# A change to a kernel

A Trainium2 kernel in raw Bass. Each change is traced through the code before it is run; then its result is given, and at the end why.

## The inputs

From the reference program:

~~~python
kernel_name = 'mk_pixart_resid_d4_seqx_r8_2682c3'
~~~

The reference program's inputs, by name, type and shape:

~~~text
x: float32 [2, 512, 128]
ctx_1024: float32 [2, 77, 128]
cond_1024: float32 [2, 128]
mask_BxS_bf0: bool [2, 512]
mask_BxS2_bf0: bool [2, 77]
L0_xcond_W_att: float32 [256, 128]
L0_xcond_V_att: float32 [128, 1]
L0_xcond_Wi: float32 [256, 384]
L0_xcond_Uh: float32 [128, 384]
L0_xcond_b: float32 [384]
L0_ffn_ws1: float32 [128, 128]
L0_ffn_bs1: float32 [128]
L0_ffn_ws2: float32 [128, 128]
L0_ffn_bs2: float32 [128]
L0_ffn_We1: float32 [31, 128, 128]
L0_ffn_Be1: float32 [31, 128]
L0_ffn_We2: float32 [31, 128, 128]
L0_ffn_Be2: float32 [31, 128]
L0_ffn_Wr: float32 [128, 31]
L0_ffn_br: float32 [31]
L1_xcond_n1_w: float32 [6, 256, 128]
L1_xcond_n1_b: float32 [6, 256]
L1_xcond_n2_w: float32 [6, 256, 128]
L1_xcond_n2_b: float32 [6, 256]
L1_xcond_n3_w: float32 [6, 256, 128]
L1_xcond_n3_b: float32 [6, 256]
L1_xcond_qkv_w: float32 [6, 384, 128]
L1_xcond_so_w: float32 [6, 128, 128]
L1_xcond_cq_w: float32 [6, 128, 128]
L1_xcond_ck_w: float32 [6, 128, 128]
L1_xcond_cv_w: float32 [6, 128, 128]
L1_xcond_co_w: float32 [6, 128, 128]
L1_xcond_f1_w: float32 [6, 512, 128]
L1_xcond_f1_b: float32 [6, 512]
L1_xcond_f2_w: float32 [6, 128, 512]
L1_xcond_f2_b: float32 [6, 128]
L1_ffn_w1: float32 [512, 128]
L1_ffn_b1: float32 [512]
L1_ffn_w2: float32 [128, 512]
L1_ffn_b2: float32 [128]
L2_xcond_q_mu: float32 [1, 1, 128]
L2_xcond_q_logsig: float32 [1, 1, 128]
L2_xcond_lnkv_g: float32 [128]
L2_xcond_lnkv_b: float32 [128]
L2_xcond_lnq_g: float32 [128]
L2_xcond_lnq_b: float32 [128]
L2_xcond_lnm_g: float32 [128]
L2_xcond_lnm_b: float32 [128]
L2_xcond_lnp_g: float32 [128]
L2_xcond_lnp_b: float32 [128]
L2_xcond_wk: float32 [128, 128]
L2_xcond_bk: float32 [128]
L2_xcond_wv: float32 [128, 128]
L2_xcond_bv: float32 [128]
L2_xcond_wq: float32 [128, 128]
L2_xcond_bq: float32 [128]
L2_xcond_wu: float32 [128, 128]
L2_xcond_bu: float32 [128]
L2_xcond_w1: float32 [128, 128]
L2_xcond_b1: float32 [128]
L2_xcond_w2: float32 [128, 128]
L2_xcond_b2: float32 [128]
L2_ffn_gate_w: float32 [128, 64]
L2_ffn_shared_gate_w: float32 [128, 1]
L2_ffn_shared_gate_up_w: float32 [128, 512]
L2_ffn_shared_down_w: float32 [256, 128]
L2_ffn_expert_gate_up_w: float32 [64, 128, 128]
L2_ffn_expert_down_w: float32 [64, 64, 128]
L3_xcond_attn1_wq: float32 [128, 1024]
L3_xcond_attn1_wk: float32 [128, 1024]
L3_xcond_attn1_wv: float32 [128, 1024]
L3_xcond_attn1_wo: float32 [1024, 128]
L3_xcond_attn1_bo: float32 [128]
L3_xcond_attn2_wq: float32 [128, 1024]
L3_xcond_attn2_wk: float32 [128, 1024]
L3_xcond_attn2_wv: float32 [128, 1024]
L3_xcond_attn2_wo: float32 [1024, 128]
L3_xcond_attn2_bo: float32 [128]
L3_xcond_ff_w1: float32 [128, 1024]
L3_xcond_ff_b1: float32 [1024]
L3_xcond_ff_w2: float32 [512, 128]
L3_xcond_ff_b2: float32 [128]
L3_xcond_norm1_w: float32 [128, 256]
L3_xcond_norm1_b: float32 [256]
L3_xcond_norm2_w: float32 [128, 256]
L3_xcond_norm2_b: float32 [256]
L3_xcond_norm3_w: float32 [128, 256]
L3_xcond_norm3_b: float32 [256]
L3_ffn_gate_w: float32 [8, 128]
L3_ffn_gate_b: float32 [8]
L3_ffn_w1: float32 [8, 128, 512]
L3_ffn_b1: float32 [8, 512]
L3_ffn_w2: float32 [8, 512, 128]
L3_ffn_b2: float32 [8, 128]
~~~

## The kernel

This version passes the check below. Parts that the changes do not touch are left out, as marked.

~~~python
import math
from collections import namedtuple
from contextlib import ExitStack, contextmanager
from itertools import chain
import numpy as np
import concourse.bass as bass
from concourse import mybir
F32 = mybir.dt.float32
BF16 = mybir.dt.bfloat16
U8 = mybir.dt.uint8
ALU = mybir.AluOpType
ACT = mybir.ActivationFunctionType
AX = mybir.AxisListType
P = 128
B, T, D = 2, 512, 128
NT = B * T // P
TPB = T // P
S = 77
EPS = 1e-5
KEEP_WARM = 1
SMALL = [("ident", 128), ("w_att_h", 128), ("w_att_e", 128), ("v_rep", 128), ("wi_x", 384), ("wi_c", 384),
# ... lines 22 to 34 left out
ROWS = [("br0", 31), ("f_b1", 512), ("f_b2", 128), ("bu", 128), ("s_b2", 128), ("lnp_g", 128), ("lnp_b", 128),
        ("xcls", 256), ("bo1", 128), ("bo2", 128), ("ffb2", 128), ("gb3", 8), ("l1f2b", 6 * 128)]
def offsets(layout):
    out, at = {}, 0
# ... lines 39 to 43 left out
    at, n = offsets(layout)[0][name]
# ... lines 45 to 57 left out
def sbuf(ctx, nc, name, shape, dt=F32):
    return ctx.enter_context(nc.sbuf_tensor(nc.get_next_instruction_name() + name, shape, dt))
# ... lines 60 to 133 left out
def recurrence(nc, k, small, nT, hist):
# ... lines 135 to 137 left out
    with ExitStack() as ctx:
# ... lines 139 to 146 left out
        total, inv, rh, hh, half, zc, zh = v2.values()
# ... lines 148 to 177 left out
        with stage(nc, "h_ready att_ps tanh_done scores exp_done u_ps inv_done rec rh_done half_done "
# ... lines 179 to 182 left out
            def _(e):
# ... lines 184 to 187 left out
                for n, (t, b) in enumerate(units):
# ... lines 189 to 194 left out
                    e.matmul(row[:, R * wide:(R + 1) * wide], uh[:, R * P:(R + 1) * P], now, start=True, stop=True,
                             skip_group_check=True)
                    e.wait_ge(s.tanh_done, n + 1)
                    e.matmul(sco[b][:, 0:S], v_rep, tanh_s[:, b, :], start=True, stop=True).then_inc(s.scores, 1)
                    e.matmul(row[:, Z * wide:(Z + 1) * wide], uh[:, Z * P:(Z + 1) * P], now, start=True, stop=True,
                             skip_group_check=True).then_inc(s.u_ps, 1)
# ... lines 201 to 342 left out
def experts(nc, k, nT, acc, gates, blocks, b2x, func):
    with ExitStack() as ctx:
# ... lines 345 to 350 left out
        with stage(nc, "turned gt biased summed up act down " + " ".join(f"load{u}" for u in range(EU))) as (block, s):
# ... lines 352 to 362 left out
            def _(e):
# ... lines 364 to 366 left out
                for i in range(NT):
                    mm = e.matmul(tile(down[1], i), gT[:, i * P:(i + 1) * P], b2x, start=(i % TPB == 0), stop=True,
                                  skip_group_check=True)
# ... lines 370 to 416 left out
def gated_experts(nc, k, nT, acc, gates, blocks):
    with ExitStack() as ctx:
# ... lines 419 to 431 left out
        with stage(nc, "gate up act hidden down summed " + " ".join(f"load{u}" for u in range(GU))) as (block, s):
# ... lines 433 to 445 left out
            def _(e):
# ... lines 447 to 455 left out
                def pair(n, u, following):
                    if following:
                        hidden(n + 1, (u + 1) % GU, True)
                    for b in range(B):
                        e.wait_ge(s.hidden, 2 * n + (b + 1))
                        e.wait_ge(s.summed, 16 * n + (8 * b + 8))
                        for i in range(TPB * b, TPB * (b + 1)):
                            for x in range(2):
                                mm = e.matmul(tile(down[x], i), hid[u % 2][64 * x:64 * x + 64, i * P:(i + 1) * P],
                                              w[u][64 * x:64 * x + 64, 2 * P:3 * P], start=(i % TPB == 0), stop=True,
                                              skip_group_check=True)
                        mm.then_inc(s.down, 1)
# ... lines 468 to 480 left out
            def _(e):
# ... lines 482 to 487 left out
                def pair(n, u, following):
                    if following:
                        hidden(n + 1, (u + 1) % 2)
                    for b in range(B):
                        e.wait_ge(s.down, 2 * n + (b + 1))
                        for x in range(2):
                            for i in range(TPB * b, TPB * (b + 1)):
                                e.wait_ge(s.summed, 16 * n + (8 * b + 4 * x + i % TPB + (13 if x else 5)))
                                column = 2 * n + x
                                e.scalar_tensor_tensor(acc[:, i, :], tile(down[x], i),
                                                       gates[:, i, column:column + 1] if isinstance(n, int) else
                                                       gates[:, i, bass.ds(column, 1)],
                                                       acc[:, i, :], ALU.mult, ALU.add).then_inc(s.summed, 1)
# ... lines 501 to 505 left out
NH = 16
# ... lines 507 to 512 left out
def project_out(nc, k, w, src, acc, rows=None):
# ... lines 514 to 550 left out
def weave(turns, **streams):
    first, layer, count, last = turns
# ... lines 553 to 640 left out
def transformer(nc, k, small, z, ctxT, own_dram, layers, masks, rows, small_dram):
    with ExitStack() as ctx:
# ... lines 643 to 649 left out
        at = offsets(SMALL)[0]["w_att_h"][0]
# ... lines 651 to 655 left out
        V = sbuf(ctx, nc, "V", [P, NT, NH, 32])
        cV = sbuf(ctx, nc, "cV", [P, B, NH, 32])
        identb = sbuf(ctx, nc, "identb", [P, P], BF16)
        shift = sbuf(ctx, nc, "shift", [P, NT])
        nmax = sbuf(ctx, nc, "nmax", [P, HG, TPB, 4])
        nmax2 = sbuf(ctx, nc, "nmax2", [P, HG, TPB, 4, 2], BF16)
        mrow = sbuf(ctx, nc, "mrow", [8, HG, T], BF16)
        prob = sbuf(ctx, nc, "prob", [P, 2, 4, T])
        o = sbuf(ctx, nc, "o", [P, HG, T])
        wide = sbuf(ctx, nc, "wide", [P, 2, T])
        inv = sbuf(ctx, nc, "inv", [P, T])
# ... lines 667 to 684 left out
        with stage(nc, "load mods filled zeroed ones bias sent own made done raised") as (block, s):
            @block.sync
            def _(e):
# ... lines 688 to 701 left out
                at = offsets(SMALL)[0]["cos"][0]
# ... lines 703 to 757 left out
        norm = {name: n for n, name in enumerate(norms)}
# ... lines 759 to 767 left out
        with stage(nc, "full0 full1 full2 full3 full4 full5 full6 full7 free0 free1 free2 free3 free4 free5 free6 free7 "
# ... lines 769 to 788 left out
            def values(a, n):
                return 4, 5 * a + n
# ... lines 791 to 793 left out
            def _(e):
                def turn(U):
# ... lines 796 to 802 left out
                def maxima(a):
                    c = a % B
                    for m in range(HG):
                        U = HG * a + m
                        for n in range(4 * TPB):
# ... lines 808 to 816 left out
                            e.matmul(k.ps[:, b, :], qS[0:ROWS_QK, c, 4 * m + j, i * P:(i + 1) * P],
                                     kS[0:ROWS_QK, c, 4 * m + j, :], start=True, stop=True,
                                     skip_group_check=True).then_inc(full[b], 1)
# ... lines 820 to 822 left out
                def attend(a):
# ... lines 824 to 838 left out
                    for t in range(HG * TPB):
                        n, x = divmod(t, TPB)
                        tau = 16 * a + t
                        for j in range(4):
# ... lines 843 to 850 left out
                            e.matmul(k.ps[:, b, :], kS[0:ROWS_ALL, c, 4 * n + j, x * P:(x + 1) * P],
                                     qS[0:ROWS_ALL, c, 4 * n + j, :], start=True, stop=True,
                                     skip_group_check=True).then_inc(full[b], 1)
# ... lines 854 to 867 left out
                def rest(r):
# ... lines 869 to 890 left out
                    if r >= B:
# ... lines 892 to 907 left out
                        for g in range(HG):
                            for i in range(TPB):
# ... lines 910 to 917 left out
                                for j in range(4):
                                    mm = e.matmul(k.ps[:, b, j * S:(j + 1) * S],
                                                  qS[0:ROWS_QK, c, 4 * g + j, i * P:(i + 1) * P],
                                                  cS[0:ROWS_QK, c, 4 * g + j, :], start=(j == 0), stop=True,
                                                  skip_group_check=True)
# ... lines 923 to 926 left out
                        for g in range(HG):
                            for j in range(4):
# ... lines 929 to 932 left out
                                e.matmul(k.ps[0:S, b, :], cS[0:ROWS_ALL, c, 4 * g + j, :],
                                         qS[0:ROWS_ALL, c, 4 * g + j, :], start=True, stop=True,
                                         skip_group_check=True).then_inc(full[b], 1)
# ... lines 936 to 967 left out
                        for i in range(TPB):
                            e.matmul(k.ps[:, use[0], i * P:(i + 1) * P], k.ones[0:1, 0:P], f2b[:, l, :], start=(i == 0), stop=False,
                                     skip_group_check=True)
# ... lines 971 to 1114 left out
            def _(e):
                def maxima(a):
                    for U in range(HG * a, HG * (a + 1)):
                        for n in range(4 * TPB):
# ... lines 1119 to 1123 left out
                            e.tensor_reduce(nmax[:, U % HG, i, j:j + 1], k.ps[:, use[0], :], AX.X, ALU.max,
                                            negate=True).then_inc(free[use[0]], 1)
# ... lines 1126 to 1133 left out
                def attend(a):
                    mine = z[:, TPB * (a % B):TPB * (a % B + 1), :]
                    for n in range(HG):
                        U = HG * a + n
# ... lines 1138 to 1158 left out
                def rest(r):
                    c, l = r % B, (r - B) // B
                    half = slice(TPB * c, TPB * (c + 1))
# ... lines 1162 to 1273 left out
            def _(e):
                def attend(a):
                    U = HG * a
# ... lines 1277 to 1290 left out
                def rest(r):
                    c, nl = r % B, r // B
                    half = slice(TPB * c, TPB * (c + 1))
                    N = HG * (r - B)
                    def root(name):
                        e.wait_ge(s.var, norm[r, name] + 1)
                        e.tensor_tensor(k.rstd[:, half], k.var[:, half], k.mhalf[:, half], ALU.pow).then_inc(s.rstd, 1)
# ... lines 1298 to 1364 left out
            def _(e):
# ... lines 1366 to 1373 left out
                def rest(r):
                    c, l, nl = r % B, (r - B) // B, r // B
                    def store(name, n, m, which, spots):
# ... lines 1377 to 1381 left out
                        e.dma_start(dst, part3[:, n, which, 0:m].unsqueeze(1).to_broadcast(dst.shape)).then_inc(jstored[spot], 16)
# ... lines 1383 to 1431 left out
def add_stream(nc, x, z):
    with stage(nc, "added") as (block, s):
        @block.vector
        def _(e):
            e.tensor_tensor(x[:], x[:], z[:], ALU.add).then_inc(s.added, 1)
ROUND = 12582912.0
F1 = 512
def quantized_net(nc, k, x, w1T, w2T, rows):
    b1, b2 = part(rows, ROWS, "f_b1"), part(rows, ROWS, "f_b2")
    with ExitStack() as ctx:
# ... lines 1442 to 1457 left out
        sc = sbuf(ctx, nc, "sc", [P, NT])
        back = sbuf(ctx, nc, "back", [P, NT])
        identb = sbuf(ctx, nc, "identb", [P, P], BF16)
        psb = k.psb
        with stage(nc, "load abs total step") as (block, s):
# ... lines 1463 to 1467 left out
            def _(e):
                e.wait_ge(s.abs, 2)
                e.matmul(k.ps[:, 0, 0:2], k.ones, wsum[:], start=True, stop=True).then_inc(s.total, 1)
            @block.vector
            def _(e):
# ... lines 1473 to 1478 left out
                e.tensor_reduce(wsum[:, 0:1], w1[:], AX.X, ALU.add, apply_absolute_value=True).then_inc(s.abs, 1)
                e.tensor_reduce(wsum[:, 1:2], w2[:], AX.XY, ALU.add, apply_absolute_value=True).then_inc(s.abs, 1)
# ... lines 1481 to 1488 left out
        def quantize(src, dst, width, n):
            with stage(nc, "sq maxed eps rstd amax step norm") as (block, s):
# ... lines 1491 to 1501 left out
                def _(e):
# ... lines 1503 to 1510 left out
                    for i in range(NT):
                        e.tensor_scalar(src[:, i, :], src[:, i, :], k.rstd[:, i:i + 1], None, ALU.mult).then_inc(s.norm, 1)
                    e.wait_ge(s.norm, NT)
# ... lines 1514 to 1518 left out
                    for i in range(NT):
                        e.tensor_scalar(src[:, i, :], src[:, i, :], sc[:, i:i + 1], ROUND, ALU.mult, ALU.add).then_inc(s.norm, 1)
                    e.wait_ge(s.norm, 2 * NT)
                    for i in range(NT):
                        e.tensor_scalar(dst[:, i, :], src[:, i, :], ROUND, 127.0, ALU.subtract, ALU.min).then_inc(s.norm, 1)
# ... lines 1524 to 1528 left out
        with stage(nc, "turned kept made scaled biased act") as (block, s):
            @block.tensor
            def _(e):
                e_b = lambda i: psb[:, i // 4, (i % 4) * P:(i % 4 + 1) * P]
                for i in range(NT):
                    e.transpose(e_b(i), xq[:, i, :], identb[:]).then_inc(s.turned, 1)
# ... lines 1535 to 1540 left out
            def _(e):
                for b in range(B):
                    e.wait_ge(s.turned, TPB * (b + 1))
                    e.activation(xqT[:, b * T:(b + 1) * T], psb[:, b, 0:T], ACT.Copy).then_inc(s.kept, 1)
# ... lines 1545 to 1554 left out
        with stage(nc, "turned kept made scaled summed") as (block, s):
            units = [(c, b) for c in range(4) for b in range(B)]
            @block.tensor
            def _(e):
                for n, (c, b) in enumerate(units):
                    if n >= 4:
                        e.wait_ge(s.kept, n - 3)
                    for i in range(TPB):
                        mm = e.transpose(psb[:, n % 4, i * P:(i + 1) * P], hq[:, TPB * b + i, c * P:(c + 1) * P], identb[:])
                    mm.then_inc(s.turned, 1)
                e.wait_ge(s.kept, 8)
                for i in range(NT):
                    for c in range(4):
                        mm = e.matmul(k.ps[:, 4 + i // TPB, (i % TPB) * P:(i % TPB + 1) * P], hqT[:, c, i * P:(i + 1) * P],
                                      w2q[:, c, :], start=(i % TPB == 0 and c == 0), stop=(c == 3), skip_group_check=True)
                mm.then_inc(s.made, 1)
            @block.scalar
            def _(e):
                for n, (c, b) in enumerate(units):
                    e.wait_ge(s.turned, n + 1)
                    e.activation(hqT[:, c, b * T:(b + 1) * T], psb[:, n % 4, 0:T], ACT.Copy).then_inc(s.kept, 1)
# ... lines 1576 to 1583 left out
def slots(nc, k, small, x, noise_T, ctx_tok, weights, rows):
    R = lambda n: part(rows, ROWS, n)
    with ExitStack() as ctx:
# ... lines 1587 to 1601 left out
        at = sbuf(ctx, nc, "at", [P, B, T])
# ... lines 1603 to 1607 left out
        both = sbuf(ctx, nc, "both", [P, B, D])
# ... lines 1609 to 1614 left out
        with stage(nc, "step var rstd turned kept kmade vmade kkept vumade sig") as (block, s):
# ... lines 1616 to 1639 left out
            def _(e):
# ... lines 1641 to 1648 left out
                for b in range(B):
                    mm = e.matmul(k.ps[0:S, 4, b * D:(b + 1) * D], vT[:, b * S:(b + 1) * S], W("wu"), start=(b == 0),
                                  stop=True, skip_group_check=True)
# ... lines 1652 to 1675 left out
        pair = lambda v: [v, v]
        with nc.Fori(0, 3):
            layer_norm(nc, k, sl, sT, pair(W("lnq_g")), pair(W("lnq_b")))
            with stage(nc, "qmade qkept logits step exps upd inv") as (block, s):
                @block.tensor
                def _(e):
                    for b in range(B):
                        e.matmul(k.ps[:, b, :], W("wq"), sT[:, b * T:(b + 1) * T], start=True, stop=True).then_inc(s.qmade, 1)
                    for b in range(B):
                        e.wait_ge(s.qkept, b + 1)
                        e.matmul(k.ps[0:S, 2 + b, :], kc[:, b * S:(b + 1) * S], qT[:, b * T:(b + 1) * T], start=True,
                                 stop=True).then_inc(s.logits, 1)
                    for b in range(B):
                        e.wait_ge(s.step, 3 * B + b + 1)
                        for i in range(TPB):
                            mm = e.matmul(k.ps[:, 4 + 2 * b + i // 2, (i % 2) * 256:(i % 2) * 256 + D + 1],
                                          at[0:S, b, i * P:(i + 1) * P], vu[0:S, b, :], start=(i % 2 == 0), stop=True,
                                          skip_group_check=True)
                        mm.then_inc(s.upd, 1)
                @block.scalar
                def _(e):
                    for b in range(B):
                        e.wait_ge(s.qmade, b + 1)
                        e.activation(qT[:, b * T:(b + 1) * T], k.ps[:, b, :], ACT.Identity, bias=W("bq")).then_inc(s.qkept, 1)
                    for b in range(B):
                        e.wait_ge(s.step, 2 * b + 2)
                        e.activation(at[0:S, b, :], k.ps[0:S, 2 + b, :], ACT.Exp, scale=math.sqrt(D), bias=mx[0:S, b:b + 1],
                                     accum_out=sm[0:S, b:b + 1]).then_inc(s.exps, 1)
                @block.vector
                def _(e):
                    for b in range(B):
                        e.wait_ge(s.logits, b + 1)
                        e.tensor_reduce(iv[0:S, b:b + 1], k.ps[0:S, 2 + b, :], AX.X, ALU.max).then_inc(s.step, 1)
                        e.wait_ge(s.step, 2 * b + 1)
                        e.tensor_scalar(mx[0:S, b:b + 1], iv[0:S, b:b + 1], -math.sqrt(D), None, ALU.mult).then_inc(s.step, 1)
                    for b in range(B):
                        e.wait_ge(s.exps, b + 1)
                        e.reciprocal(iv[0:S, b:b + 1], sm[0:S, b:b + 1]).then_inc(s.step, 1)
                    for b in range(B):
                        e.wait_ge(s.step, 2 * B + b + 1)
                        e.tensor_scalar(at[0:S, b, :], at[0:S, b, :], iv[0:S, b:b + 1], 1e-8, ALU.mult, ALU.add).then_inc(s.step, 1)
                    for b in range(B):
                        e.wait_ge(s.upd, b + 1)
                        ps = k.ps[:, 4 + 2 * b:6 + 2 * b, :].rearrange("p c (i d) -> p (c i) d", i=2)
                        e.reciprocal(ic[:, TPB * b:TPB * (b + 1)].unsqueeze(2), ps[:, :, D:D + 1]).then_inc(s.inv, 1)
                        e.wait_ge(s.inv, 10 * b + 1)
                        for i in range(TPB):
                            n = TPB * b + i
                            e.scalar_tensor_tensor(sl[:, n, :], ps[:, i, 0:D], ic[:, n:n + 1], sl[:, n, :], ALU.mult,
                                                   ALU.add).then_inc(s.inv, 1)
                        e.wait_ge(s.inv, 10 * b + 5)
                        for i in range(TPB):
                            n = TPB * b + i
                            e.tensor_tensor(sl[:, n, :], sl[:, n, :], R("bu"), ALU.add).then_inc(s.inv, 1)
                        e.wait_ge(s.inv, 10 * b + 9)
                        e.memset(up[:, 0, 0:1], 0.0).then_inc(s.inv, 1)
            layer_norm(nc, k, sl, sT, pair(W("lnm_g")), pair(W("lnm_b")))
            hidden_layer(nc, k, [W("w1")], [W("b1")], sT, [hid[:]], ACT.Gelu)
            project_out(nc, k, [W("w2")], [hid[:]], sl)
            with stage(nc, "step stats aggr var rstd norm out") as (block, s):
                @block.vector
                def _(e):
                    for b in range(B):
                        a = sl[:, TPB * b:TPB * (b + 1), :]
                        e.tensor_tensor(a, a, both[:, b, :].unsqueeze(1).to_broadcast([P, TPB, D]), ALU.add).then_inc(s.step, 1)
                    for i in range(NT):
                        e.wait_ge(s.step, i // TPB + 1)
                        e.bn_stats(k.st[:, i, :], sl[:, i, :]).then_inc(s.stats, 1)
                    for i in range(NT):
                        e.wait_ge(s.stats, i + 1)
                        e.bn_aggr(k.mv[:, i, :], k.st[:, i, :]).then_inc(s.aggr, 1)
                    e.wait_ge(s.aggr, NT)
                    e.tensor_scalar(k.var[:], k.mv[:, :, 1], EPS, None, ALU.add).then_inc(s.var, 1)
                    e.wait_ge(s.rstd, 1)
                    for i in range(NT):
                        e.tensor_scalar(sl[:, i, :], sl[:, i, :], k.mv[:, i, 0:1], k.rstd[:, i:i + 1],
                                        ALU.subtract, ALU.mult).then_inc(s.norm, 1)
                    e.wait_ge(s.norm, NT)
                    wide = lambda n: R(n).unsqueeze(1).to_broadcast([P, NT, D])
                    e.tensor_tensor(sl[:], sl[:], wide("lnp_g"), ALU.mult).then_inc(s.out, 1)
                    e.wait_ge(s.out, 1)
                    e.tensor_tensor(sl[:], sl[:], wide("lnp_b"), ALU.add).then_inc(s.out, 1)
                @block.gpsimd
                def _(e):
                    e.wait_ge(s.var, 1)
                    e.tensor_tensor(k.rstd[:], k.var[:], k.mhalf[:], ALU.pow).then_inc(s.rstd, 1)
        add_stream(nc, x, sl)
NH3, DH3 = 16, 64
def attention3(nc, k, srcT, keysT, keys, w_qkv, wo, bo, x):
    nk = len(keys[0])
# ... lines 1766 to 1786 stand in the diff
                e.dma_start(wos[:], wo.rearrange("(c p) n -> p c n", p=P)).then_inc(s.load, 16)
                e.wait_ge(s.load, 16)
# ... lines 1789 to 1803 stand in the diff
                for n in range(NP3 - 2, NP3):
                    G = b * NP3 + n
                    pair(G, n, n % 2, b, None if G == LAST else ((n + 1) % NP3, b + (n + 1) // NP3))
        first = lambda G: isinstance(G, int) and G == 0
        early = lambda G: isinstance(G, int) and G < 2
        with stage(nc, "load0 load1 qk qkept vmade vkept mps mred high split turned rows sc prob av added sums inv "
                       "norm") as (block, s):
            @block.sync
            def _(e):
                for u in range(2):
                    e.dma_start(w[u][:], w_qkv[u]).then_inc((s.load0, s.load1)[u], 16)
                for b in range(B):
                    with e.Fori(1 - b, NP3 // 2) as turn:
                        for u in range(2):
                            e.wait_ge(s.vmade, turn * 2 + (u + b * NP3 - 1))
                            e.dma_start(w[u][:], w_qkv[turn * 2 + u]).then_inc((s.load0, s.load1)[u], 16)
            @block.tensor
            def _(e):
                def project(G, u, b):
# ... lines 1823 to 1856 stand in the diff
                def pair(G, n, u, b, following):
                    if following:
                        b1 = following[1]
                        e.wait_ge((s.load0, s.load1)[1 - u], (G - u) * 8 + 16 * (u + 1))
                        project(G + 1, 1 - u, b1)
                    def weigh(x_):
# ... lines 1863 to 1925 stand in the diff
                def pair(G, n, u, b, following):
                    if following:
                        keep_qk(G + 1, 1 - u)
                    for x_, (_, cnt) in enumerate(keys[b]):
                        slot = x_ % 2 if nk > 1 else u
                        for a in range(2):
                            e.wait_ge(s.sc, G * (2 * nk) + (2 * x_ + a + 1))
                            if a == 0 and not (first(G) and (x_ < 2 or nk == 1)) and not (nk == 1 and early(G)):
                                e.wait_ge(s.av, G * nk + (x_ - 1))
                                if nk > 1:
                                    e.wait_ge(s.added, G * (nk - 1) + (1 if x_ >= 2 else x_ - 1))
                                else:
# ... lines 1938 to 1971 stand in the diff
                    def pair(G, n, u, b, following):
                        for x_ in range(1, nk):
                            e.wait_ge(s.prob, G * (2 * nk) + (2 * x_ + 2))
                            if x_ == 1:
                                if not first(G):
                                    e.wait_ge(s.sums, G)
                                e.tensor_tensor(psum_keys[:], prob[:, 0], prob[:, 1], ALU.add).then_inc(s.added, 1)
                            else:
                                e.wait_ge(s.added, G * (nk - 1) + (x_ - 1))
                                e.tensor_tensor(psum_keys[:], psum_keys[:], prob[:, x_ % 2], ALU.add).then_inc(s.added, 1)
                    run_pairs(e, pair)
        project_out(nc, k, [wos[:, c, :] for c in range(NP3)], [oT[:, c, :] for c in range(NP3)], x, bo)
def glu_net(nc, k, nT, w, x, rows):
    W = lambda n: part(w, CROSS3, n)
    units = [(c, b) for c in range(4) for b in range(B)]
    with ExitStack() as ctx:
        g = sbuf(ctx, nc, "g", [P, 4, B * T])
        hid = sbuf(ctx, nc, "hid", [P, 4, B * T])
        with stage(nc, "made act out") as (block, s):
            @block.tensor
            def _(e):
                for n, (c, b) in enumerate(units):
                    if n >= 4:
                        e.wait_ge(s.out, n - 3)
                    v = 2 * (n % 4)
                    e.matmul(k.ps[:, v, :], W("fw1")[:, 512 + c * P:512 + (c + 1) * P], nT[:, b * T:(b + 1) * T], start=True, stop=True)
                    e.matmul(k.ps[:, v + 1, :], W("fw1")[:, c * P:(c + 1) * P], nT[:, b * T:(b + 1) * T], start=True,
                             stop=True).then_inc(s.made, 1)
            @block.scalar
            def _(e):
                for n, (c, b) in enumerate(units):
                    e.wait_ge(s.made, n + 1)
# ... lines 2004 to 2006 left out
            def _(e):
                for n, (c, b) in enumerate(units):
# ... lines 2009 to 2011 left out
        project_out(nc, k, [W("fw2")[:, c * P:(c + 1) * P] for c in range(4)], [hid[:, c, :] for c in range(4)], x,
                    part(rows, ROWS, "ffb2"))
def model(nc, A, out):
    with ExitStack() as ctx:
        k = Shared()
        small = sbuf(ctx, nc, "small", [P, sum(n for _, n in SMALL)])
        rows = sbuf(ctx, nc, "rows", [P, sum(n for _, n in ROWS[:-1])])
# ... lines 2019 to 2030 left out
        ps = ctx.enter_context(nc.psum_tensor("ps", [P, 8, 512], F32))
        k.ps = ps[:]
        k.psb = ps[:].bitcast(BF16)
        g_ = lambda n: part(small, SMALL, n)
        R = lambda n: part(rows, ROWS, n)
        k.ident, k.tri, k.ones, k.cos, k.sin, k.condT = (g_(n) for n in "ident tri ones cos sin condT".split())
        with stage(nc, "load half") as (block, s):
            @block.sync
            def _(e):
                e.dma_start(x[:], A["x"].rearrange("(i p) d -> p i d", p=P)).then_inc(s.load, 16)
                e.dma_start(small[:], A["small"]).then_inc(s.load, 16)
                e.dma_start(rows[:], A["rows"].to_broadcast([P, rows.shape[1]])).then_inc(s.load, 16)
# ... lines 2043 to 2045 left out
            def _(e):
                e.memset(k.mhalf[:], -0.5).then_inc(s.half, 1)
# ... lines 2048 to 2064 left out
        quantized_net(nc, k, x, A["qw1"], A["qw2"], rows)
        layer_norm(nc, k, x, nT)
        slots(nc, k, small, x, nT[:], ctx_tok, A["slot"], rows)
# ... lines 2068 to 2071 left out
        with ExitStack() as c:
# ... lines 2073 to 2088 left out
            glu_net(nc, k, nT, w, z, rows)
        add_stream(nc, x, z)
        layer_norm(nc, k, x, nT)
        with ExitStack() as c:
            g8 = sbuf(c, nc, "g8", [P, NT, 8])
            router(nc, k, nT, g_("wr3"), 8, 1, g8, bias=R("gb3"), capacity=160)
            with stage(nc, "spread") as (block, s):
                @block.vector
                def _(e):
                    e.tensor_copy(gates[:, :, 0:32].rearrange("p i (x c) -> p i x c", c=4),
                                  g8[:].unsqueeze(3).to_broadcast([P, NT, 8, 4])).then_inc(s.spread, 1)
# ... lines 2100 to 2105 left out
def laid_out(a):
    f = np.float32
    z = lambda *s: np.zeros(s, f)
    def pack(layout, parts):
        out = z(P, sum(n for _, n in layout))
        at = 0
        for name, n in layout:
            v = parts[name]
            assert v.shape[1] == n, (name, v.shape, n)
            out[:v.shape[0], at:at + n] = v
            at += n
        return out
    col = lambda v: np.asarray(v).reshape(-1, P).T
    ctx, cond = a["ctx_1024"], a["cond_1024"]
    half = 4
    inv = 1.0 / 10000.0 ** (np.arange(half, dtype=f) / half)
    ang = np.arange(T, dtype=f)[:, None] * inv.astype(f)
# ... lines 2123 to 2131 left out
    small = pack(SMALL, dict(
# ... lines 2133 to 2137 left out
        tri=np.triu(np.ones((P, P), f), 1), ones=np.ones((P, P), f), wr2=wr2, wr3=a["L3_ffn_gate_w"].T, b2x3=b2x3))
    def blocks(pairs):
        return np.stack([np.concatenate([w1, w2, b1[:, None]], 1) for w1, w2, b1 in pairs])
    blocks0 = blocks([(a["L0_ffn_We1"][e], a["L0_ffn_We2"][e], a["L0_ffn_Be1"][e]) for e in range(31)]
                     + [(a["L0_ffn_ws1"], a["L0_ffn_ws2"], a["L0_ffn_bs1"])])
    cut = lambda c: slice(c * P, (c + 1) * P)
# ... lines 2144 to 2159 left out
    for i in range(6):
        g = lambda n: a["L1_xcond_" + n][i]
        q, kk, v = (g("qkv_w")[cut(n)] for n in range(3))
        own.append(pack(OWN, dict(
            n1=g("n1_w").T, n2=g("n2_w").T, n3=g("n3_w").T, nb1=col(g("n1_b")), nb2=col(g("n2_b")), nb3=col(g("n3_b")),
            q=q.T, qs=q[swap].T, k=kk.T, ks=kk[swap].T, v=v.T, so=spread_rows(g("so_w").T))))
# ... lines 2166 to 2172 left out
    slot = pack(SLOT, dict(q_mu=col(s_("q_mu")), q_ls=col(s_("q_logsig")),
                           **{n: col(s_(n)) for n in "lnkv_g lnkv_b lnq_g lnq_b lnm_g lnm_b bk bv bq b1".split()},
# ... lines 2175 to 2183 left out
    rows = np.concatenate([np.asarray(row[n]).reshape(1, -1) for n, _ in ROWS[:-1]], 1)
# ... lines 2185 to 2205 left out
~~~

## The check

Each version is built for the chip and then run in the instruction-level simulator with its race detector on. The run must end, and the outputs must be finite and agree with the reference within bounds. A version can fail by a data race, a semaphore race, a deadlock, NaN or inf, wrong values, a read of memory that it has not written, or a refusal by the build. The simulator fills memory that was never written with NaN and refuses most reads of bytes that still belong to an earlier tile.

## Change 1, to the kernel above

~~~diff
--- before.py
+++ after.py
@@ -1766,21 +1766,25 @@
     NKB = sum(n for _, n in keys[0])
     NP3 = NH3 // 2
     LAST = B * NP3 - 1
-    groups = [(a, [i]) for a in range(2) for i in range(TPB)] if nk > 1 else [(a, list(range(TPB))) for a in range(2)]
+    groups = [[i] for i in range(TPB)] if nk > 1 else [list(range(TPB))]
     NG = len(groups)
+    halves = [slice(0, T // 2), slice(T // 2, T)] if nk > 1 else [slice(0, T)]
+    NI = len(halves)
     with ExitStack() as ctx:
         w = [sbuf(ctx, nc, f"w{u}", [P, 3, P]) for u in range(2)]
-        q = [sbuf(ctx, nc, f"q{u}", [P, 2, T]) for u in range(2)]
-        kk = [sbuf(ctx, nc, f"kk{u}", [P, 2, T]) for u in range(2)]
+        q = [sbuf(ctx, nc, f"q{u}", [P, T]) for u in range(2)]
+        kk = [sbuf(ctx, nc, f"kk{u}", [P, T]) for u in range(2)]
         V = [sbuf(ctx, nc, f"V{u}", [P, nk, P]) for u in range(2)]
+        high_low = [sbuf(ctx, nc, f"high_low{u}", [P, T], BF16) for u in range(2)]
         wos = sbuf(ctx, nc, "wos", [P, NP3, D])
         nmax = sbuf(ctx, nc, "nmax", [P, 2, TPB])
         nmax2 = sbuf(ctx, nc, "nmax2", [P, 2, TPB, 2], BF16)
         prob = sbuf(ctx, nc, "prob", [P, 2, 2, T])
         psum_keys = sbuf(ctx, nc, "psum_keys", [P, 2, T])
-        inv = sbuf(ctx, nc, "inv", [P, 1, T])
+        inv = sbuf(ctx, nc, "inv", [P, T])
         oT = sbuf(ctx, nc, "oT", [P, NP3, B * T])
         identb = sbuf(ctx, nc, "identb", [P, P], BF16)
+        onesb = sbuf(ctx, nc, "onesb", [P, P], BF16)
         with stage(nc, "load set") as (block, s):
             @block.sync
             def _(e):
@@ -1789,15 +1793,12 @@
             @block.vector
             def _(e):
                 e.tensor_copy(identb[:], k.ident).then_inc(s.set, 1)
-                for u in range(2):
-                    e.memset(kk[u][64:66, :, :], 1.0).then_inc(s.set, 1)
+                e.memset(onesb[:], 1.0).then_inc(s.set, 1)
         def run_pairs(nc_engine, pair):
             for b in range(B):
-                lo = 2 if b == 0 else 0
-                if b == 0:
-                    for n in range(2):
-                        pair(n, n, n, b, (n + 1, b))
-                with nc_engine.Fori(lo // 2, (NP3 - 2) // 2) as turn:
+                for n in range(2):
+                    pair(n + b * NP3, n, n, b, (n + 1, b))
+                with nc_engine.Fori(1, (NP3 - 2) // 2) as turn:
                     for u in range(2):
                         n = turn * 2 + u
                         pair(n + b * NP3, n, u, b, (n + 1, b))
@@ -1823,34 +1824,45 @@
                     k0 = keys[b][0][0]
                     if not first(G):
                         e.wait_ge(s.rows, G)
+                        e.wait_ge(s.vkept, G)
                     e.matmul(k.ps[:, 0, :], w[u][:, 0, :], srcT[:, b * T:(b + 1) * T], start=True, stop=True)
                     e.matmul(k.ps[:, 1, 0:NKB], w[u][:, 1, :], keysT[:, k0:k0 + NKB], start=True, stop=True).then_inc(s.qk, 1)
                 def values(G, u, b):
-                    if not early(G):
-                        e.wait_ge(s.inv, G - 1)
+                    e.wait_ge(s.qkept, G * 2 + 2)
                     for x_, (k0, cnt) in enumerate(keys[b]):
-                        mm = e.matmul(k.ps[0:cnt, 7, x_ * P:(x_ + 1) * P], keysT[:, k0:k0 + cnt], w[u][:, 2, :],
+                        mm = e.matmul(k.ps[0:cnt, 1, x_ * P:(x_ + 1) * P], keysT[:, k0:k0 + cnt], w[u][:, 2, :],
                                       start=(x_ == 0), stop=True, skip_group_check=True)
                     mm.then_inc(s.vmade, 1)
                 def max_scores(G, u, m):
-                    a, tiles = groups[m]
-                    if not (first(G) and m < 2):
-                        e.wait_ge(s.mred, G * NG + (m - 1))
-                    for c, i in enumerate(tiles):
-                        mm = e.matmul(k.ps[:, 2 + m % 2, c * NKB:(c + 1) * NKB], q[u][0:DH3, a, i * P:(i + 1) * P],
-                                      kk[u][0:DH3, a, 0:NKB], start=(c == 0), stop=True, skip_group_check=True)
+                    if not (first(G) and m == 0):
+                        e.wait_ge(s.mred, G * NG + m)
+                    for c, i in enumerate(groups[m]):
+                        for a in range(2):
+                            head = slice(DH3 * a, DH3 * (a + 1))
+                            mm = e.matmul(k.ps[:, 2 + a, c * NKB:(c + 1) * NKB], q[u][head, i * P:(i + 1) * P],
+                                          kk[u][head, 0:NKB], start=(c == 0), stop=True, skip_group_check=True)
                     mm.then_inc(s.mps, 1)
                 def turn_max(G):
                     e.wait_ge(s.split, G + 1)
-                    for a in range(2):
-                        for i in range(TPB):
-                            mm = e.matmul(k.ps[64:66, a, i * P:(i + 1) * P], nmax2[:, a, i, :], identb[:],
+                    if not early(G):
+                        e.wait_ge(s.inv, (G - 1) * NI)
+                    for i in range(TPB):
+                        for a in range(2):
+                            mm = e.matmul(k.ps[DH3 * a:DH3 * a + 2, 0, i * P:(i + 1) * P], nmax2[:, a, i, :], identb[:],
                                           start=(i == 0), stop=True, skip_group_check=True)
                     mm.then_inc(s.turned, 1)
+                def sum_up(G, u, b):
+                    if nk > 1:
+                        e.wait_ge(s.added, G * (nk - 1) + (nk - 1))
+                    cnt = keys[b][0][1]
+                    for a in range(2):
+                        mm = e.matmul(k.ps[DH3 * a:DH3 * a + DH3, 0, :], k.ones[0:cnt, 0:DH3],
+                                      psum_keys[:, a, :] if nk > 1 else prob[0:cnt, u, a, :], start=True, stop=True,
+                                      skip_group_check=True)
+                    mm.then_inc(s.sums, 1)
                 e.wait_ge(s.load0, 16)
                 project(0, 0, 0)
                 values(0, 0, 0)
-                e.wait_ge(s.qkept, 4)
                 for m in range(NG):
                     max_scores(0, 0, m)
                 turn_max(0)
@@ -1863,63 +1875,61 @@
                         e.wait_ge(s.prob, G * (2 * nk) + (2 * x_ + 2))
                         if x_ == 0:
                             e.wait_ge(s.vkept, G + 1)
-                            if not first(G):
-                                e.wait_ge(s.norm, G)
+                            if not early(G):
+                                e.wait_ge(s.norm, G - 1)
                         cnt = keys[b][x_][1]
                         slot = x_ % 2 if nk > 1 else u
                         for a in range(2):
-                            mm = e.matmul(k.ps[64 * a:64 * a + 64, 6, :], V[u][0:cnt, x_, 64 * a:64 * a + 64],
+                            mm = e.matmul(k.ps[DH3 * a:DH3 * a + DH3, 6 + u, :], V[u][0:cnt, x_, DH3 * a:DH3 * a + DH3],
                                           prob[0:cnt, slot, a, :], start=(x_ == 0), stop=(x_ == nk - 1), skip_group_check=True)
                         mm.then_inc(s.av, 1)
-                    made = 0
                     for x_, (k0, cnt) in enumerate(keys[b]):
                         if x_ == 0:
                             e.wait_ge(s.rows, G + 1)
                         at = k0 - keys[b][0][0]
+                        if not (first(G) and x_ == 0):
+                            e.wait_ge(s.prob, G * (2 * nk) + 2 * x_)
                         for a in range(2):
-                            if not (first(G) and x_ == 0):
-                                e.wait_ge(s.prob, G * (2 * nk) + (2 * x_ - 1 + a))
-                            e.matmul(k.ps[0:cnt, 4 + a, :], kk[u][0:66, a, at:at + cnt], q[u][0:66, a, :],
-                                     start=True, stop=True).then_inc(s.sc, 1)
-                        if following and x_ == 0:
-                            values(G + 1, 1 - u, b1)
+                            head = slice(DH3 * a, DH3 * (a + 1))
+                            e.matmul(k.ps[0:cnt, 4 + a, :], kk[u][head, at:at + cnt], q[u][head, :], start=True, stop=False)
+                        for a in range(2):
+                            two = slice(DH3 * a, DH3 * a + 2)
+                            e.matmul(k.ps[0:cnt, 4 + a, :], onesb[two, 0:cnt], high_low[u][two, :],
+                                     start=False, stop=True).then_inc(s.sc, 1)
+                        if x_ == 0 and not first(G):
+                            if following:
+                                e.wait_ge(s.qkept, G * 2 + 3)
+                            sum_up(G - 1, 1 - u, keys_of_before(n, b))
                         if x_:
                             weigh(x_ - 1)
                         if following:
-                            if x_ == min(1, nk - 1):
-                                e.wait_ge(s.qkept, G * 4 + 8)
-                            upto = NG if x_ == nk - 1 else 3 * x_
-                            while made < upto:
-                                max_scores(G + 1, 1 - u, made)
-                                made += 1
+                            if x_ == min(2, nk - 1):
+                                values(G + 1, 1 - u, b1)
+                            if x_ == 0:
+                                e.wait_ge(s.qkept, G * 2 + 4)
+                            max_scores(G + 1, 1 - u, x_)
                     weigh(nk - 1)
                     if following:
                         turn_max(G + 1)
-                        e.wait_ge(s.vkept, G + 2)
-                    if nk > 1:
-                        e.wait_ge(s.added, G * (nk - 1) + (nk - 1))
-                    cnt = keys[b][0][1]
-                    for a in range(2):
-                        mm = e.matmul(k.ps[64 * a:64 * a + 64, 7, :], k.ones[0:cnt, 0:64],
-                                      psum_keys[:, a, :] if nk > 1 else prob[0:cnt, u, a, :], start=True, stop=True,
-                                      skip_group_check=True)
-                    mm.then_inc(s.sums, 1)
+                def keys_of_before(n, b):
+                    return b - 1 if isinstance(n, int) and n == 0 else b
                 run_pairs(e, pair)
+                e.wait_ge(s.inv, LAST * NI)
+                sum_up(LAST, LAST % 2, B - 1)
             @block.scalar
             def _(e):
                 def keep_qk(G, u):
                     e.wait_ge(s.qk, G + 1)
-                    for a in range(2):
-                        e.activation(q[u][0:DH3, a, :], k.ps[64 * a:64 * a + 64, 0, :], ACT.Copy).then_inc(s.qkept, 1)
-                        e.activation(kk[u][0:DH3, a, 0:NKB], k.ps[64 * a:64 * a + 64, 1, 0:NKB], ACT.Copy).then_inc(s.qkept, 1)
+                    e.activation(q[u][:], k.ps[:, 0, :], ACT.Copy).then_inc(s.qkept, 1)
+                    e.activation(kk[u][:, 0:NKB], k.ps[:, 1, 0:NKB], ACT.Copy).then_inc(s.qkept, 1)
                 def keep_v(G, u, b):
                     cnt = keys[b][0][1]
                     e.wait_ge(s.vmade, G + 1)
-                    e.activation(V[u][0:cnt, :, :], k.ps[0:cnt, 7, 0:nk * P].rearrange("p (x d) -> p x d", d=P),
+                    e.activation(V[u][0:cnt, :, :], k.ps[0:cnt, 1, 0:nk * P].rearrange("p (x d) -> p x d", d=P),
                                  ACT.Copy).then_inc(s.vkept, 1)
                 def keep_rows(G, u):
                     e.wait_ge(s.turned, G + 1)
-                    e.activation(q[u][64:66, :, :], k.ps[64:66, 0:2, :], ACT.Copy).then_inc(s.rows, 1)
+                    e.activation(high_low[u][0:DH3 + 2, :], k.ps[0:DH3 + 2, 0, :], ACT.Copy).then_inc(s.rows, 1)
                 keep_qk(0, 0)
                 keep_v(0, 0, 0)
                 keep_rows(0, 0)
@@ -1938,34 +1948,58 @@
                                     e.wait_ge(s.sums, G - 1)
                             e.activation(prob[0:cnt, slot, a, :], k.ps[0:cnt, 4 + a, :], ACT.Exp,
                                          scale=1.0 / math.sqrt(DH3)).then_inc(s.prob, 1)
-                        if following and x_ == 0:
+                        if following and x_ == min(2, nk - 1):
                             keep_v(G + 1, 1 - u, following[1])
                     if following:
                         keep_rows(G + 1, 1 - u)
                 run_pairs(e, pair)
             @block.vector
             def _(e):
-                def take_max(G):
-                    for m, (a, tiles) in enumerate(groups):
-                        e.wait_ge(s.mps, G * NG + (m + 1))
-                        e.tensor_reduce(nmax[:, a, tiles[0]:tiles[-1] + 1],
-                                        k.ps[:, 2 + m % 2, 0:len(tiles) * NKB].rearrange("p (i n) -> p i n", n=NKB),
-                                        AX.X, ALU.max, negate=True).then_inc(s.mred, 1)
+                def take_max(G, m):
+                    tiles = groups[m]
+                    e.wait_ge(s.mps, G * NG + (m + 1))
+                    e.tensor_reduce(nmax[:, :, tiles[0]:tiles[-1] + 1],
+                                    k.ps[:, 2:4, 0:len(tiles) * NKB].rearrange("p a (i n) -> p a i n", n=NKB),
+                                    AX.X, ALU.max, negate=True).then_inc(s.mred, 1)
+                def split_max(G):
                     e.wait_ge(s.mred, G * NG + NG)
                     e.tensor_copy(nmax2[:, :, :, 0], nmax[:]).then_inc(s.high, 1)
                     e.wait_ge(s.high, G + 1)
                     e.tensor_tensor(nmax2[:, :, :, 1], nmax[:], nmax2[:, :, :, 0], ALU.subtract).then_inc(s.split, 1)
-                take_max(0)
-                def pair(G, n, u, b, following):
-                    if following:
-                        take_max(G + 1)
+                def invert(G, half):
                     e.wait_ge(s.sums, G + 1)
-                    e.reciprocal(inv[:, 0, :], k.ps[:, 7, :]).then_inc(s.inv, 1)
-                    e.wait_ge(s.inv, G + 1)
+                    if not first(G):
+                        e.wait_ge(s.norm, G)
+                    e.reciprocal(inv[:, halves[half]], k.ps[:, 0, halves[half]]).then_inc(s.inv, 1)
+                def normalise(G, n, u, b):
+                    e.wait_ge(s.inv, G * NI + NI)
                     e.wait_ge(s.av, G * nk + nk)
                     e.tensor_tensor(oT[:, n:n + 1, b * T:(b + 1) * T] if isinstance(n, int) else
-                                    oT[:, bass.ds(n, 1), b * T:(b + 1) * T], k.ps[:, 6:7, :], inv[:], ALU.mult).then_inc(s.norm, 1)
+                                    oT[:, bass.ds(n, 1), b * T:(b + 1) * T], k.ps[:, 6 + u:7 + u, :], inv[:].unsqueeze(1),
+                                    ALU.mult).then_inc(s.norm, 1)
+                for m in range(NG):
+                    take_max(0, m)
+                split_max(0)
+                def pair(G, n, u, b, following):
+                    done = [] if first(G) else list(range(NI))
+                    if nk == 1 and done:
+                        invert(G - 1, 0)
+                    for m in range(NG):
+                        if following:
+                            take_max(G + 1, m)
+                        if nk > 1 and m in done:
+                            invert(G - 1, m)
+                        if m == NI - 1 and done:
+                            if isinstance(n, int) and n == 0:
+                                normalise(G - 1, NP3 - 1, 1 - u, b - 1)
+                            else:
+                                normalise(G - 1, n - 1, 1 - u, b)
+                    if following:
+                        split_max(G + 1)
                 run_pairs(e, pair)
+                for half in range(NI):
+                    invert(LAST, half)
+                normalise(LAST, NP3 - 1, LAST % 2, B - 1)
             if nk > 1:
                 @block.gpsimd
                 def _(e):
~~~

### Trace

1. The hunks in order.
 - Setup: `groups` becomes tile lists, and `halves`/`NI` are new. `q`/`kk` shrink to [P, T] each, `high_low` and `onesb` (BF16) are added, and `inv` loses a dim. SBUF shrinks overall: four tiles each lose 2 KiB per partition, against 2 × 1 KiB + 256 B added.
 - Stage "load set": the `kk` ones memset goes, and the `onesb` memset comes.
 - `run_pairs`: n = 0, 1 are peeled for both b, then Fori(1, 3).
 - Tensor: bank 1 now also holds values, banks 2 and 3 hold the maxima of both heads, bank 0 holds q, turned rows and sums, and banks 6+u hold av. Sums move one pair later.
 - Scalar: `keep_qk` is two copies, `keep_v` reads bank 1, and `keep_rows` copies 66 partitions.
 - Vector: `take_max(G, m)` and `split_max` run one pair ahead, and `invert` and `normalise` lag one pair.

2. Loop indices. Fori(1, 3) gives n = 2..5, with 0, 1, 6, 7 as ints, so all eight pairs run for each b. At b = 1, n = 0, G is the int 8, and `first` and `early` are false. `keys_of_before` gives b-1 there, and `normalise(G - 1, NP3 - 1, 1 - u, b - 1)` targets pair 7 with u = 1. `LAST` = 15 has u = 1 = `LAST % 2`. The indices agree.

3. Bank 0: can q, sums and turned rows collide?
 - `project(G+1)` waits `s.rows` ≥ G+1, so rows of G are copied.
 - `sum_up(G-1)` follows `e.wait_ge(s.qkept, G * 2 + 3)`. With two increments per pair, 2(G+1)+1 is the q copy of G+1.
 - `invert(G-1, ·)` waits `s.sums` ≥ G.
 - `turn_max(G+1)` waits `s.inv` ≥ G·NI, which is both halves of 0..G-1.
 - Pair 0: `turn_max(1)` is early, and no sum has been written.
 - Pair 1: `turn_max(2)` waits NI, supplied by `invert(0)` in vector's pair 1.
 - End: in pair 15 nothing projects, and rows 16 was waited before `sum_up(14)`. Then `inv` ≥ 15·NI precedes `sum_up(15)`.
 
 Every handover has a wait.

4. Does `high_low[u][0:DH3 + 2, :]` read unwritten PSUM on partitions 2..63? At G = 0, `project` wrote all 128 partitions × 512 columns of bank 0. Later, either `project` or `sum_up` (64 + 64 partitions) did. `start` at i == 0 clears bits, not data, as the Trainium skill's PSUM page states, in the quadrants at 0 and 64. Partitions 2..63 are therefore finite leftovers, and the consumers read only `two`, rows 0:2 and 64:66. The columns i = 1..3 find clear bits and overwrite. The read is of written bytes.

5. Bank 1. `values(G)` waits `qkept` ≥ 2G+2, so kk of G is copied. `project(G+1)` waits `vkept` ≥ G+1, so V of G is copied. At G = 0, project, qkept 2, values, vkept 1, then project(1) is consistent. V[1-u] is rewritten after `vmade` G+2, and those matmuls come after `weigh` of G-1; the skill's TensorE page says matmuls complete in program order. It is ordered.

6. Banks 2 and 3. `max_scores(G, m)` waits `mred` ≥ G·NG+m, i.e. the previous group's reduce over both banks. Head 0 uses row tile 0 into bank 2, and head 1 uses row tile 64 into bank 3, so two row tiles never share a bank. With nk = 1, four tiles × 77 = 308 columns fit, and start only at c = 0 serves each bank. `take_max` reads [P, 2, 1, 512] or [P, 2, 4, 77] and writes a matching nmax slice. The call `max_scores(G + 1, 1 - u, x_)` covers all groups only if nk equals NG. Given TPB = 4 self tiles, or 1, that holds; the call sites are left out, but the V copy of `nk * P` columns within one bank and the two `groups` forms fit it.

7. Scores in banks 4 and 5. Two fp32 matmuls with `start=True, stop=False` go one to each bank, then K = 2 BF16 matmuls with `start=False` add. Is the second pair able to race the first within a bank? Head 0 uses rows 0..63 and its pair rows 0..1, so their row groups overlap; head 1 likewise at 64. Completion is in order. Bits are set over 0:cnt × 512 by the first. `onesb` and `high_low` are both BF16, onesb was written in the earlier stage, and high_low in `keep_rows`, waited by `s.rows` ≥ G+1. `prob` ≥ 2nk·G + 2x frees both banks.

8. Banks 6+u. `weigh(0)` waits `s.norm` ≥ G-1 unless early, i.e. normalise of G-2, the last reader of that bank. G = 0 and 1 are first uses of 6 and 7. `normalise(G-1)` waits `av` ≥ G·nk and `inv` ≥ G·NI. `inv` is single, and `invert(G-1)` waits `norm` ≥ G-1, so the earlier multiply has read it.

9. Deadlock, nk = 4, middle pair G = 5.
 - PE: project(6), scores x=0, `qkept` 13, `added` 15, sums 5, `qkept` 14, max_scores(6, 0).
 - Scalar does keep_qk(6) first, then exps.
 - Pool's first add of pair 5 waits `sums` ≥ 5, supplied at x = 0.
 - Exp x = 2 needs `av` 21 and `added` 16: weigh(0) is issued after scores x = 1, and the add needs prob 44. Both are reached.
 - Vector: take_max(6, 0), invert half 0 (sums 5), take_max(6, 1), half 1, normalise(4) (av 20, complete in pair 4), two more maxima, split.
 - turn_max(6) then has split 7 and inv 10.
 
 No cycle appears.

10. nk = 1: PE sums, values, max_scores(G+1, 0), weigh; vector inverts, takes the max, normalises, splits. `sum_up(G-1)` reads prob slot 1-u. Scalar rewrites slot u only after `sums` ≥ G-1, which covers G-2. No cycle here either.

11. `nmax` is overwritten by `take_max(G+1, 0)` after split of G reads it: `mps` of G+1 follows PE's wait on `split` G+1. `nmax2` is read by `turn_max(G)` before those matmuls. `psum_keys` is rewritten after `sums` ≥ G. Weight reload on `vmade` stays valid, since values still follow project for each G.

12. Arithmetic: one row each of high and low is multiplied by ones and summed, as the two added rows were. Oversized or illegal operands do not appear; reciprocal and multiply take one PSUM input each.

13. The riskiest new access is bank 0's triple use, closed by `e.wait_ge(s.inv, (G - 1) * NI)` in `turn_max` together with the `qkept` wait before `sum_up`. No traced place fails, so the forecast is a pass; the remaining doubt lies with the wide `high_low` copy and the mixed-dtype accumulation.

Verdict before the run: it passes the check (chance of passing: 82 in 100).

### Result

The version passed the check. It also gave the right result on a Trainium2 chip.

## Why change 1 passed

A near version failed with a data race:

~~~text
PsumBankConflict: PSUM bank conflict (core 0): PE WRITE(ps) and the earlier DVE READ(ps) both use PSUM bank 0, partitions 0-31, and nothing orders them: the earlier instruction is DVE instruction #16994 and engine PE is only synchronized with DVE instructions through #16992.
Prior Instruction I-64592 : DVE Reciprocal wait:S[I-62604norm]>=14 out=[dt.float32@I-62545inv_set+256:[[512, 128], [1, 256]]] in=[dt.float32@ps_set+256:[[4096, 128], [1, 256]]]  update:S[I-62603inv]++1
[cut]
~~~

From that version to this one:

~~~diff
--- before.py
+++ after.py
@@ -1915,4 +1915,5 @@
                     return b - 1 if isinstance(n, int) and n == 0 else b
                 run_pairs(e, pair)
+                e.wait_ge(s.inv, LAST * NI)
                 sum_up(LAST, LAST % 2, B - 1)
             @block.scalar
~~~

PSUM bank 0 carries q, the turned maxima and the softmax sums in turn. Up to and including `sum_up(14)`, each `sum_up(G)` comes after `turn_max(G + 1)` has been issued, and its `e.wait_ge(s.inv, (G - 1) * NI)` (for its own G) covers the earlier reciprocals. In pair 15 `following` is None, so no `turn_max` runs after the vector engine begins `invert(14, ·)`. The only line then holding `sum_up(LAST, LAST % 2, B - 1)` behind those reads is `e.wait_ge(s.inv, LAST * NI)`, 30 when nk > 1.

The near version lacks exactly that line. Its message names a DVE Reciprocal with `norm]>=14`, reading bank 0 from column 256 over 256 columns. That is `invert(14, 1)`, the second half of the reciprocal for pair 14. The PE write is not named by id; likely it is the first matmul of `sum_up(15)`. PE knew DVE only through #16992, likely `split_max(15)`, which `turn_max(15)` awaited; with `take_max` skipped, the two reciprocals come next, so the second fits #16994.

The rule, from the message and the Trainium skill's PSUM page, is that two engines must not use one bank and partition quadrant unordered. The full version passed the simulator and, as a separate result, ran correctly on the chip.

The trace in hindsight. The forecast was right. Step 3 decided it, with "Then `inv` ≥ 15·NI precedes `sum_up(15)`"; that is 30 for nk > 1, the line the near version lacks.

Step 13 is false in crediting bank 0's closure to the wait "in `turn_max` together with the `qkept` wait before `sum_up`". No `turn_max(16)` exists, and in pair 15 the `qkept` wait is skipped; `s.rows` ≥ 16 guards `sum_up(14)`, and `e.wait_ge(s.inv, LAST * NI)` guards `sum_up(15)`.

The counts in step 9 for G = 5 (13, 15, 21, 16, 44, 10) recompute correctly. Step 6 rested on left-out call sites for nk = 4. The result settles both doubts left open: the wide `high_low` copy and the mixed-dtype accumulation.

To carry over. When work on a shared PSUM bank is delayed by one loop trip, check the drained last trip separately: a wait that rides on the next trip's work is absent there, so the bank's reuse needs its own wait unless one already taken covers the other engine's earlier accesses.
